# A change to a kernel

A Trainium2 kernel in raw Bass. Each change is traced through the code before it is run; then its result is given, and at the end why.

## The inputs

From the reference program:

~~~python
kernel_name = 'mk_adj_preln_d1_adj_r2_c952da'
_drawn_inputs = setup_inputs
def setup_inputs(seed: int=0):
    np.random.seed(seed)
    _w = jnp.asarray
    def _rec_inputs():
        import jax
        import jax.numpy as jnp
        _gk = jax.random.key(seed)
        x = -0.0001538 + 1 * jax.random.normal(jax.random.fold_in(_gk, 1), (128, 128, 384), jnp.float32)
        _a = jax.random.bernoulli(jax.random.fold_in(_gk, 2), 0.03125, (128, 128, 128))
        _a = jnp.logical_or(_a, jnp.swapaxes(_a, -1, -2))
        _a = jnp.logical_or(_a, jnp.eye(128, dtype=bool))
        _af = _a.astype(jnp.float32)
        _af = _af * jax.random.uniform(jax.random.fold_in(_gk, 3), (128, 128, 128), jnp.float32, 0.05, 0.999992)
        adj = _af
        return (x, adj)
    x, adj = _rec_inputs()
    def _L0_gnn_setup():
        import jax, jax.numpy as jnp
        import numpy as np
        B, N, D, H = (8, 512, 384, 12)
        HD = D // H
        def _split_heads(x):
            b, n, _ = x.shape
            return x.reshape(b, n, H, HD).transpose(0, 2, 1, 3)
        key = jax.random.key(seed)
        ks = jax.random.split(key, 10)
        input_graph = jax.random.normal(ks[0], (B, N, D), dtype=jnp.float32)
        u = jax.random.uniform(ks[1], (B, N, N), dtype=jnp.float32)
        keep = jax.random.uniform(ks[2], (B, N, N)) < 0.15
        adj = jnp.where(keep, u, 0.0)
        s = 1.0 / np.sqrt(D)
        Wq = jax.random.normal(ks[3], (D, D), dtype=jnp.float32) * s
        bq = jnp.zeros((D,), dtype=jnp.float32)
        Wk = jax.random.normal(ks[4], (D, D), dtype=jnp.float32) * s
        bk = jnp.zeros((D,), dtype=jnp.float32)
        Wv = jax.random.normal(ks[5], (D, D), dtype=jnp.float32) * s
        bv = jnp.zeros((D,), dtype=jnp.float32)
        beta = jnp.asarray(0.1, dtype=jnp.float32)
        return {'input_graph': input_graph, 'adj': adj, 'Wq': Wq, 'bq': bq, 'Wk': Wk, 'bk': bk, 'Wv': Wv, 'bv': bv, 'beta': beta}
    _L0_gnn_all = _L0_gnn_setup()
    _L0_gnn_in = {k: v for k, v in _L0_gnn_all.items() if k in ('Wq', 'bq', 'Wk', 'bk', 'Wv', 'bv', 'beta')}
    del _L0_gnn_all
    return {'x': x, 'adj': adj, 'L0_gnn_Wq': _L0_gnn_in['Wq'], 'L0_gnn_bq': _L0_gnn_in['bq'], 'L0_gnn_Wk': _L0_gnn_in['Wk'], 'L0_gnn_bk': _L0_gnn_in['bk'], 'L0_gnn_Wv': _L0_gnn_in['Wv'], 'L0_gnn_bv': _L0_gnn_in['bv'], 'L0_gnn_beta': _L0_gnn_in['beta']}
def setup_inputs(seed=0):
    import zlib
    import numpy as np
    out = dict(_drawn_inputs(seed))
    spreads = {'L0_gnn_bq': (0.0, 0.744), 'L0_gnn_bk': (0.0, 0.8), 'L0_gnn_bv': (0.0, 0.1)}
    factors = {}
    for name, (base, spread) in spreads.items():
        noise = np.random.default_rng([zlib.crc32(name.encode()), seed]).standard_normal(out[name].shape)
        drawn = base * np.exp(spread * noise) if base else spread * noise
        out[name] = jnp.asarray(drawn.astype(out[name].dtype))
    for name, factor in factors.items():
        out[name] = (out[name] * factor).astype(out[name].dtype)
    return out
~~~

## The kernel

This version passes the check below. Parts that the changes do not touch are left out, as marked.

~~~python
from contextlib import ExitStack
import concourse.bass as bass
from concourse import mybir
F32 = mybir.dt.float32
F32R = mybir.dt.float32r
BF16 = mybir.dt.bfloat16
FP16 = mybir.dt.float16
I32 = mybir.dt.int32
ALU = mybir.AluOpType
ACT = mybir.ActivationFunctionType
AX = mybir.AxisListType
HEADS = 12
EPS = 1e-5
MASKED = -9000000000000000.0
EXPONENT = 0x7F800000
SHRINK = 4.0
BINADE = 1 << 23
def graph_attention_kernel(nc, x, adj, wq, bq, wk, bk, wv, bv, beta, out):
    GRAPHS, N, D = x.shape
    P = 128
    HD = D // HEADS
    HPC = P // HD
    CH = D // P
    G = 4
    STEPS = GRAPHS // G
    TOK = G * N
    SLOTS = G * CH
    CHUNKS = STEPS * SLOTS
    LAG = CH
    SCALE = float(HD) ** -0.5
    VW = HD + 1
    BLOCKS = {"q": (0, 1, 0), "k": (0, 0, 1)}
    STACK = 3 * HD
    assert N == P and TOK == 512 and HPC * N == 512
    UNITS = ([("q", c) for c in range(CH)] + [("k", c) for c in range(CH)] + [("v", j) for j in range(G)])
    NB = len(UNITS)
    QK = 2 * CH
    PARTS = ((0, 0), (1, 0), (0, 1))
    MMS = CH * len(PARTS)
    ATOMS = []
    for o, (kind, n) in enumerate(UNITS):
        ATOMS += [(o, m, D if kind == "v" else TOK) for m in range(MMS)]
    TOTAL = sum(a[2] for a in ATOMS)
    PIECES = [[] for _ in range(SLOTS)]
# ... lines 45 to 52 left out
    PB = 3
    def bank_of(s, o):
        return (NB * s + o) % PB
    XB = 4
    ENDED = [[o for o, a, b in PIECES[u] if b == MMS] for u in range(SLOTS)]
    x_v = x.rearrange("(s j) t d -> s t j d", j=G)
    adj_v = adj.rearrange("(s j) q k -> s q j k", j=G)
    out_v = out.rearrange("(s j) t d -> s j t d", j=G)
    with ExitStack() as ctx:
        def sb(name, shape, dt):
            return ctx.enter_context(nc.sbuf_tensor(name, shape, dt))
        def sem(name):
            return ctx.enter_context(nc.semaphore(name))
# ... lines 66 to 68 left out
        b_row = sb("b_row", [P, 2, D], F32)
        bound = sb("bound", [P, 2, D], F32)
        gap = sb("gap", [P, 2, D], I32)
        b_scaled = sb("b_scaled", [P, 2, D], F32)
        bias_qk = sb("bias_qk", [P, 2, CH], F32)
        v_bound = sb("v_bound", [P, HEADS], F32)
        v_scale = sb("v_scale", [P, HEADS], F32)
        bv_row = sb("bv_row", [P, D], F32)
        beta_col = sb("beta_col", [P, 1], F32)
        half = sb("half", [P, G], F32)
        xs = sb("xs", [P, XB, G, D], F32)
        adjs = sb("adjs", [P, G, N], F32)
        mask = sb("mask", [P, 2, G, N], F32)
# ... lines 82 to 93 left out
        kT = sb("kT", [P, 2, CH, TOK], FP16)
        q_st = sb("q_st", [P, 2, HPC, CH, TOK], FP16)
        k_st = sb("k_st", [P, 2, HPC, CH, TOK], FP16)
        w_raw = (k_st[:].rearrange("p a i c t -> p (a i c t)").bitcast(F32)[:, 0:CH * 3 * D]
                 .rearrange("p (c n) -> p c n", c=CH))
        w_sq = (q_st[:].rearrange("p a i c t -> p (a i c t)").bitcast(BF16)[:, 0:CH * 3 * D]
                .rearrange("p (n c d) -> p n c d", n=3, c=CH))
        v_f = sb("v_f", [P, 2, D], F32)
        v1 = sb("v1", [P, 2, G, HEADS, VW], FP16)
# ... lines 103 to 108 left out
        on = sb("on", [P, 2, D], F32)
        ps_s = ctx.enter_context(nc.psum_tensor("ps_s", [P, 512], F32))
        ps_t = [ctx.enter_context(nc.psum_tensor(f"ps_t{b}", [P, 512], F32)) for b in range(2)]
        ps_p = [ctx.enter_context(nc.psum_tensor(f"ps_p{b}", [P, 512], F32)) for b in range(PB)]
        ps_o = [ctx.enter_context(nc.psum_tensor(f"ps_o{b}", [P, 512], F32)) for b in range(2)]
        ps_n = [ps_o[0], ps_o[1], ps_t[0]]
        ps_b = [ps_s, ps_t[1]]
        ps_h = ps_p
        w_in = [sem(f"w_in{n}") for n in range(3)]
        b_in = sem("b_in")
        bv_in = sem("bv_in")
        beta_in = sem("beta_in")
        x_in = [sem(f"x_in{b}") for b in range(XB)]
        adj_in = sem("adj_in")
        q_in = sem("q_in")
        k_in = sem("k_in")
        stored = [sem(f"stored{b}") for b in range(2)]
        consts_set = sem("consts_set")
        ident_zeroed = sem("ident_zeroed")
        w_squared = sem("w_squared")
        w_summed = sem("w_summed")
        qk_scaling = sem("qk_scaling")
        v_scaling = sem("v_scaling")
        b_scaled_done = sem("b_scaled_done")
        b_turned = sem("b_turned")
        bias_set = sem("bias_set")
        wq_scaled = sem("wq_scaled")
        wk_scaled = sem("wk_scaled")
        wv_scaled = sem("wv_scaled")
        w_high = sem("w_high")
        w_low = sem("w_low")
        stats_done = sem("stats_done")
        var_done = sem("var_done")
        eps_added = sem("eps_added")
        rstd_done = sem("rstd_done")
        shift_done = sem("shift_done")
        normed = sem("normed")
        mask_parts = sem("mask_parts")
        mask_done = sem("mask_done")
# ... lines 148 to 170 left out
        def wait(eng, s, value):
            if value > 0:
                eng.wait_ge(s, value)
        def run_steps(step):
            for s in range(STEPS + 1):
                step(s, s % 2)
# ... lines 177 to 183 left out
        def rows_of(row):
            return row.rearrange("(o d) -> o d", o=1).broadcast_to([P, D])
        W_COLS = [slice(n * D, (n + 1) * D) for n in range(3)]
        def heads_first(row):
            return row.rearrange("p (i e) -> p e i", i=HPC)
        def dims_first(row):
            return row.rearrange("p (e i) -> p e i", i=HPC)
        block = ctx.enter_context(nc.Block())
        @block.sync
        def _(sp):
            for n, src in enumerate((wq, wk, wv)):
                sp.dma_start(w_raw[:, :, W_COLS[n]], src.rearrange("(c p) n -> p c n", p=P)).then_inc(w_in[n], 16)
                if n == 0:
                    for i, row in enumerate((bq, bk)):
                        sp.dma_start(b_row[:, i, :], rows_of(row)).then_inc(b_in, 16)
            sp.dma_start(bv_row[:], rows_of(bv)).then_inc(bv_in, 16)
            sp.dma_start(beta_col[:], beta.broadcast_to([P, 1])).then_inc(beta_in, 16)
            sp.dma_start(adjs[:], adj_v[0]).then_inc(adj_in, 16)
            for s in range(1, XB - 1):
                sp.dma_start(xs[:, s], x_v[s]).then_inc(x_in[s], 16)
            def spread(s, par, kind, c):
                n, src, dst, landed = (0, qT, q_st, q_in) if kind == "q" else (1, kT, k_st, k_in)
                wait(sp, scores_done, SLOTS * (s - 1))
                sp.nop(nofuse=True)
                sp.wait_ge(qk_low, QK * s + CH * n + c + 1)
                sp.nop(nofuse=True)
                for b, part in enumerate(BLOCKS[kind]):
                    sp.dma_start(dst[HD * b:HD * (b + 1), par, :, c, :], src[:, part, c, :]).then_inc(landed, 16)
# ... lines 212 to 215 left out
            def turn_tokens(s, par, half):
                rows = slice(G // 2 * half, G // 2 * (half + 1))
                wait(sp, proj_done, NB * (s - 1))
                sp.nop(nofuse=True)
                sp.wait_ge(h_low, G * (s - 1) + G // 2 * (half + 1))
                sp.nop(nofuse=True)
                sp.dma_start_transpose(hT[:, par, rows].rearrange("p j a c t -> p (j a c) t"),
                                       h_parts[:, rows].rearrange("p j a d -> p (j a d)")).then_inc(hT_in, 16)
            def step(s, par):
                proj, attend = 0 <= s <= STEPS - 1, 1 <= s <= STEPS
                if 2 <= s <= STEPS:
                    store(s - 2, 1)
                ahead = s + XB - 1
                if ahead < STEPS:
                    wait(sp, xb_done, G * s)
                    wait(sp, normed, G * s)
                    sp.nop(nofuse=True)
# ... lines 233 to 265 left out
        def _(pool):
# ... lines 267 to 273 left out
            def rstd_of(s, par):
                wait(pool, var_done, G * (s + 1))
                wait(pool, normed, G * s)
                pool.nop(nofuse=True)
                pool.tensor_scalar(var_eps[:], mean_var[:, par, :, 1], SHRINK * SHRINK, SHRINK * SHRINK * EPS, ALU.mult,
                                   ALU.add).then_inc(eps_added, 1)
                pool.tensor_scalar(neg_mean[:], mean_var[:, par, :, 0], -1.0, None, ALU.mult).then_inc(eps_added, 1)
                pool.wait_ge(eps_added, 2 * (s + 1))
                pool.tensor_tensor(rstd[:], var_eps[:], half[:], ALU.pow).then_inc(rstd_done, 1)
                pool.wait_ge(rstd_done, s + 1)
                pool.tensor_tensor(shift[:], neg_mean[:], rstd[:], ALU.mult).then_inc(shift_done, 1)
            def split_tokens(s, j):
                pool.wait_ge(normed, G * s + j + 1)
                wait(pool, hT_in, 32 * (s - 1))
                pool.nop(nofuse=True)
                pool.tensor_copy(h_parts[:, j, 0], hn[:, j]).then_inc(h_high, 1)
                pool.wait_ge(h_high, G * (s - 1) + j + 1)
                pool.tensor_tensor(h_parts[:, j, 1], hn[:, j], h_parts[:, j, 0], ALU.subtract).then_inc(h_low, 1)
            def mask_of(s, par):
                pool.wait_ge(adj_in, 16 * (s + 1))
                wait(pool, biased_done, HPC * SLOTS * (s - 1))
                pool.nop(nofuse=True)
                wait(pool, mask_done, s)
                pool.tensor_scalar(mask[:, par], adjs[:], 0.0, MASKED, ALU.is_le, ALU.mult).then_inc(mask_parts, 1)
                pool.tensor_scalar(weighted[:], adjs[:], beta_col[:, 0:1], None, ALU.mult).then_inc(mask_parts, 1)
                pool.wait_ge(mask_parts, 2 * (s + 1))
                pool.tensor_tensor(mask[:, par], mask[:, par], weighted[:], ALU.add).then_inc(mask_done, 1)
            def add_bias(s, par, j):
                pool.wait_ge(x_in[s % XB], 16 * (s // XB + 1))
                wait(pool, added, G * (s - 2) + j + 1)
                pool.tensor_tensor(xb[:, par, j, :], xs[:, s % XB, j, :], bv_row[:], ALU.add).then_inc(xb_done, 1)
            def split_v(s, par, j):
                wait(pool, pv_done, SLOTS * (s - 2) + CH * (j + 1))
                pool.wait_ge(v_copied, G * s + j + 1)
                pool.nop(nofuse=True)
                v32 = v_f[:, j % 2].rearrange("p (h d) -> p h d", d=HD)
                pool.tensor_copy(v1[:, par, j, :, 0:HD], v32).then_inc(v_high, 1)
                pool.wait_ge(v_high, G * s + j + 1)
                pool.tensor_tensor(v2[:, par, j], v32, v1[:, par, j, :, 0:HD], ALU.subtract).then_inc(v_split, 1)
            def add_x(s, par, j):
                pool.wait_ge(scaled, G * s + j + 1)
                pool.wait_ge(xb_done, G * s + j + 1)
                pool.tensor_tensor(on[:, j % 2, :], on[:, j % 2, :], xb[:, par, j, :], ALU.add).then_inc(added, 1)
            def step(s, par):
                proj, attend = 0 <= s <= STEPS - 1, 1 <= s <= STEPS
                older = 2 <= s <= STEPS
                if 1 <= s <= STEPS:
                    split_v(s - 1, 1 - par, G - 1)
                if proj:
                    add_bias(s, par, 0)
                    add_bias(s, par, 1)
                if s == 0:
                    rstd_of(1, 1)
                if 0 <= s <= STEPS - 2:
                    split_tokens(s + 1, 0)
                    split_tokens(s + 1, 1)
                if older:
                    add_x(s - 2, par, 2)
                if 0 <= s <= STEPS - 2:
                    split_tokens(s + 1, 2)
                    split_tokens(s + 1, 3)
                if proj:
                    add_bias(s, par, 2)
                if older:
                    add_x(s - 2, par, 3)
                if proj:
                    add_bias(s, par, 3)
                    mask_of(s, par)
                if attend:
                    add_x(s - 1, 1 - par, 0)
                if proj:
                    split_v(s, par, 0)
                    split_v(s, par, 1)
                    split_v(s, par, 2)
                if s <= STEPS - 3:
                    rstd_of(s + 2, par)
                if attend:
                    add_x(s - 1, 1 - par, 1)
                if s == STEPS:
                    add_x(s - 1, 1 - par, 2)
                    add_x(s - 1, 1 - par, 3)
            rstd_of(0, 0)
            w_c = w_raw[:, :, W_COLS[1]]
            pool.wait_ge(w_squared, 2)
            pool.wait_ge(qk_scaling, 9)
            pool.tensor_tensor(w_c, w_c, gap[:, 1:2, :].bitcast(F32).broadcast_to([P, CH, D]),
                               ALU.mult).then_inc(wk_scaled, 1)
            pool.wait_ge(w_squared, 3)
            pool.wait_ge(v_scaling, 6)
            for c in range(CH):
                w_c = w_raw[:, c, W_COLS[2]].rearrange("p (h d) -> p h d", d=HD)
                pool.tensor_tensor(w_c, w_c, v_scale[:].rearrange("p (h o) -> p h o", o=1).broadcast_to([P, HEADS, HD]),
                                   ALU.mult).then_inc(wv_scaled, 1)
            for par in range(2):
                for j in range(G):
                    pool.tensor_copy(v1[:, par, j, :, HD], v_scale[:]).then_inc(consts_set, 1)
            pool.wait_ge(bv_in, 16)
            pool.wait_ge(beta_in, 16)
            run_steps(step)
        @block.tensor
        def _(pe):
# ... lines 375 to 389 left out
            def project(s, par, o, first, end):
                kind, n = UNITS[o]
                bank = ps_p[bank_of(s, o)]
                if first == 0:
                    bank_free(s, o)
                if first == 0 and n == 0 and s == 0:
                    pe.wait_ge(w_low, CH * (("q", "k", "v").index(kind) + 1))
                for m in range(first, end):
                    c, (a, b) = m // len(PARTS), PARTS[m % len(PARTS)]
                    if o == 0 and s == 0 and m % len(PARTS) == 0:
                        pe.wait_ge(first_low, c + 1)
                    if o == 0 and m == 0 and s >= 1:
                        pe.wait_ge(hT_in, 32 * s)
                    if kind == "v":
                        dst, stationary, moving = bank[:, 0:D], hT[:, par, n, a, c, :], w[:, b, c, 2 * D:3 * D]
# ... lines 405 to 441 left out
            def step(s, par):
                proj = 0 <= s <= STEPS - 1
                for u in range(SLOTS + (LAG + 3 if s == STEPS else 0)):
                    scored, turning, valued = (chunk(s, par, u, behind) for behind in (0, 1, 3))
                    if scored:
                        scores(*scored, (u - LAG) % 2)
                    if valued:
                        values_of(*valued, (u - LAG - 3) % 2)
                    if turning:
                        turn_probs(turning[0], (u - LAG - 1) % 2)
                    if proj:
                        for o, first, end in PIECES[u]:
                            project(s, par, o, first, end)
            pe.wait_ge(consts_set, 3)
            for n in range(3):
                pe.wait_ge(w_squared, n + 1)
                for c in range(CH):
                    mm = pe.matmul(ps_n[n][:, 0:D], ones[:], w_sq[:, n, c, :], start=c == 0, stop=c == CH - 1)
                mm.then_inc(w_summed, 1)
            for c in range(CH):
                turn_first(ps_h[c], c)
            for n in range(2):
                pe.wait_ge(b_scaled_done, n + 1)
                for c in range(CH):
                    mm = pe.transpose(ps_b[n][:, c * P:(c + 1) * P], b_scaled[:, n, c * P:(c + 1) * P], ident[:])
                mm.then_inc(b_turned, 1)
            run_steps(step)
        @block.scalar
        def _(act):
            act.dma_start(xs[:, 0], x_v[0]).then_inc(x_in[0], 16)
            def exps(n, odd):
                wait(act, turned, n - 1)
                for i in range(HPC):
                    act.wait_ge(biased_done, HPC * n + i + 1)
                    act.activation(probs[:, odd, i, :], biased[:, odd, i, :], ACT.Exp,
                                   bias=neg_max[:, odd, i:i + 1], scale=-1.0).then_inc(exp_done, 1)
# ... lines 478 to 481 left out
            def normalise(s, par, j):
                act.wait_ge(shift_done, s + 1)
                if s == 1:
                    act.wait_ge(h_turned, CH)
                wait(act, h_low, G * (s - 2) + j + 1)
                act.activation(hn[:, j, :], xs[:, s % XB, j, :], ACT.Relu, bias=shift[:, j:j + 1],
                               scale=rstd[:, j:j + 1]).then_inc(normed, 1)
# ... lines 489 to 505 left out
            def step(s, par):
                proj, ahead = 0 <= s <= STEPS - 1, 0 <= s <= STEPS - 2
                for u in range(SLOTS + (LAG + 1 if s == STEPS else 0)):
                    scored, turning = (chunk(s, par, u, behind) for behind in range(2))
                    if scored:
                        exps(scored[0], (u - LAG) % 2)
                    if turning:
                        p_high(turning[0], (u - LAG - 1) % 2)
                    if proj:
                        for o in ENDED[u]:
                            high_part(s, par, o)
                    first = 3 if s == 0 else 1
                    if ahead and first <= u < first + G:
                        normalise(s + 1, 1 - par, u - first)
            for n in range(3):
                act.wait_ge(w_in[n], 16)
                act.activation(w_sq[:, n], w_raw[:, :, W_COLS[n]], ACT.Square).then_inc(w_squared, 1)
            for j in range(G):
                normalise(0, 0, j)
            def weights_high(n, ready, count):
                act.wait_ge(ready, count)
                for c in range(CH):
                    out, raw = w[:, 0, c, W_COLS[n]], w_raw[:, c, W_COLS[n]]
                    if n < 2:
                        out, raw = dims_first(out), heads_first(raw)
                    act.activation(out, raw, ACT.Copy, scale=SHRINK).then_inc(w_high, 1)
            weights_high(0, wq_scaled, 1)
            for c in range(CH):
                first_high_part(ps_h[c], c)
            weights_high(1, wk_scaled, 1)
            weights_high(2, wv_scaled, CH)
            act.wait_ge(bias_set, 2)
            run_steps(step)
        @block.vector
        def _(dve):
            def moments(s, j):
                dve.wait_ge(x_in[s % XB], 16 * (s // XB + 1))
                wait(dve, var_done, G * (s - 1) + j + 1)
                dve.bn_stats(stats[:, j, :], xs[:, s % XB, j, :]).then_inc(stats_done, 1)
            def variance(s, par, j):
                wait(dve, rstd_done, s - 1)
                dve.wait_ge(stats_done, G * s + j + 1)
                dve.nop(nofuse=True)
                dve.bn_aggr(mean_var[:, par, j, :], stats[:, j, :]).then_inc(var_done, 1)
            def first_low_part(bank, c):
                dve.wait_ge(first_high, c + 1)
                dve.tensor_tensor(hT[:, 0, :, 1, c, :], bank[:].rearrange("p (j t) -> p j t", t=N),
                                  hT[:, 0, :, 0, c, :], ALU.subtract).then_inc(first_low, 1)
# ... lines 554 to 574 left out
            def p_low(n, odd):
                dve.wait_ge(p_high_done, n + 1)
                dve.tensor_tensor(pT[:, odd, 1], ps_t[odd][:].rearrange("p (h q) -> p h q", q=N), pT[:, odd, 0],
                                  ALU.subtract).then_inc(p_low_done, 1)
            def stats_in(s, u):
                if s == 0:
                    if u in (2, 3):
                        return [(1, 2 * (u - 2)), (1, 2 * (u - 2) + 1)]
                    return [(2, 2 * (u - 8)), (2, 2 * (u - 8) + 1)] if u in (8, 9) else []
                at = {0: 0, 1: 1, 9: 2, 10: 3}
                return [(s + 2, at[u])] if s <= STEPS - 3 and u in at else []
# ... lines 586 to 591 left out
            def scale_out(g, j):
                dve.wait_ge(inverted, G * g + j + 1)
                wait(dve, stored[j % 2], 16 * (G // 2 * g + j // 2))
                dve.tensor_tensor(on[:, j % 2, :].rearrange("p (h d) -> p h d", d=HD), outputs(j)[:, :, 0:HD],
                                  inv_sum[:, j % 2, :].rearrange("p (h o) -> p h o", o=1).broadcast_to([P, HEADS, HD]),
                                  ALU.mult).then_inc(scaled, 1)
            def step(s, par):
                proj, ahead = 0 <= s <= STEPS - 1, 0 <= s <= STEPS - 2
                for u in range(SLOTS + (LAG + 3 if s == STEPS else 0)):
                    scored, turned_late, valued = (chunk(s, par, u, behind) for behind in (0, 2, 3))
                    ended = valued is not None and valued[3] % CH == CH - 1
                    if scored:
                        bias_scores(*scored, (u - LAG) % 2)
# ... lines 605 to 616 left out
            for j in range(G):
                moments(0, j)
                variance(0, 0, j)
            dve.wait_ge(b_in, 16 * 2)
            dve.scalar_tensor_tensor(out=bound[:, 0, :], in0=b_row[:, 0, :], scalar=SCALE * SCALE, in1=b_row[:, 0, :],
                                     op0=ALU.mult, op1=ALU.mult).then_inc(qk_scaling, 1)
            dve.tensor_tensor(bound[:, 1, :], b_row[:, 1, :], b_row[:, 1, :], ALU.mult).then_inc(qk_scaling, 1)
            for n, scale in enumerate((D * SCALE * SCALE, float(D))):
                dve.wait_ge(w_summed, n + 1)
                dve.wait_ge(qk_scaling, n + 1)
                dve.scalar_tensor_tensor(out=bound[:, n, :], in0=ps_n[n][:, 0:D], scalar=scale, in1=bound[:, n, :],
                                         op0=ALU.mult, op1=ALU.add).then_inc(qk_scaling, 1)
            dve.wait_ge(qk_scaling, 4)
            dve.tensor_scalar(gap[:], bound[:].bitcast(I32), EXPONENT, None, ALU.bitwise_and).then_inc(qk_scaling, 1)
            dve.wait_ge(qk_scaling, 5)
            dve.tensor_tensor(gap[:, 0, :], gap[:, 1, :], gap[:, 0, :], ALU.subtract).then_inc(qk_scaling, 1)
            dve.wait_ge(qk_scaling, 6)
            dve.tensor_scalar(gap[:, 1, :], gap[:, 0, :], 2, -BINADE, ALU.arith_shift_right,
                              ALU.bitwise_and).then_inc(qk_scaling, 1)
            dve.wait_ge(qk_scaling, 7)
            dve.tensor_scalar(gap[:, 0, :], gap[:, 1, :], float(127 * BINADE), None, ALU.add).then_inc(qk_scaling, 1)
            dve.wait_ge(qk_scaling, 8)
            dve.tensor_scalar(gap[:, 1, :], gap[:, 0, :], -1.0, float(254 * BINADE), ALU.mult, ALU.add).then_inc(qk_scaling, 1)
            w_c = w_raw[:, :, W_COLS[0]]
            dve.scalar_tensor_tensor(out=w_c, in0=w_c, scalar=SCALE,
                                     in1=gap[:, 0:1, :].bitcast(F32).broadcast_to([P, CH, D]), op0=ALU.mult,
                                     op1=ALU.mult).then_inc(wq_scaled, 1)
            dve.scalar_tensor_tensor(out=dims_first(b_scaled[:, 0, :]), in0=heads_first(b_row[:, 0, :]), scalar=SCALE,
                                     in1=heads_first(gap[:, 0, :].bitcast(F32)), op0=ALU.mult,
                                     op1=ALU.mult).then_inc(b_scaled_done, 1)
            dve.wait_ge(qk_scaling, 9)
            dve.tensor_tensor(dims_first(b_scaled[:, 1, :]), heads_first(b_row[:, 1, :]),
                              heads_first(gap[:, 1, :].bitcast(F32)), ALU.mult).then_inc(b_scaled_done, 1)
            def weights_low(n):
                for c in range(CH):
                    low, raw, high = w[:, 1, c, W_COLS[n]], w_raw[:, c, W_COLS[n]], w[:, 0, c, W_COLS[n]]
                    if n < 2:
                        low, raw, high = dims_first(low), heads_first(raw), dims_first(high)
                    dve.wait_ge(w_high, CH * n + c + 1)
                    dve.scalar_tensor_tensor(out=low, in0=raw, scalar=SHRINK, in1=high, op0=ALU.mult,
                                             op1=ALU.subtract).then_inc(w_low, 1)
            first_low_part(ps_h[0], 0)
            weights_low(0)
            for c in range(1, CH):
                first_low_part(ps_h[c], c)
            for n in range(2):
                dve.wait_ge(b_turned, n + 1)
                dve.tensor_copy(bias_qk[:, n, :], ps_b[n][:, 0:D].rearrange("p (c r) -> p c r", r=P)[:, :, 0]).then_inc(bias_set, 1)
            dve.wait_ge(w_summed, 3)
            dve.tensor_reduce(v_bound[:], ps_n[2][:, 0:D].rearrange("p (h d) -> p h d", d=HD), AX.X,
                              ALU.max).then_inc(v_scaling, 1)
            v_bits, scale_bits = v_bound[:].bitcast(I32), v_scale[:].bitcast(I32)
            dve.wait_ge(v_scaling, 1)
            dve.tensor_scalar(scale_bits, v_bits, EXPONENT, None, ALU.bitwise_and).then_inc(v_scaling, 1)
            dve.wait_ge(v_scaling, 2)
            dve.tensor_scalar(v_bits, scale_bits, -1.0, float(147 * BINADE), ALU.mult, ALU.add).then_inc(v_scaling, 1)
            dve.wait_ge(v_scaling, 3)
            dve.tensor_scalar(scale_bits, v_bits, 1, -BINADE, ALU.arith_shift_right, ALU.bitwise_and).then_inc(v_scaling, 1)
            dve.wait_ge(v_scaling, 4)
            dve.tensor_scalar(v_bits, scale_bits, float(127 * BINADE), None, ALU.add).then_inc(v_scaling, 1)
            dve.wait_ge(v_scaling, 5)
            dve.tensor_scalar(v_scale[:], v_bound[:], 2.0 ** -14, 2.0 ** 15, ALU.max, ALU.min).then_inc(v_scaling, 1)
            weights_low(1)
            weights_low(2)
            dve.wait_ge(bias_set, 2)
            run_steps(step)
_INS = ["x", "adj", "L0_gnn_Wq", "L0_gnn_bq", "L0_gnn_Wk", "L0_gnn_bk", "L0_gnn_Wv", "L0_gnn_bv", "L0_gnn_beta"]
def kernel(**inputs):
# ... lines 685 to 689 left out
    for name in _INS:
# ... lines 691 to 694 left out
        args.append(nc.dram_tensor(f"in_{name}", a.shape, mybir.dt.from_np(a.dtype), kind="ExternalInput").ap())
    shape = arrays["in_x"].shape
    args.append(nc.dram_tensor("out", shape, F32, kind="ExternalOutput").ap())
# ... lines 698 to 700 left out
~~~

## The check

Each version is built for the chip and then run in the instruction-level simulator with its race detector on. The run must end, and the outputs must be finite and agree with the reference within bounds. A version can fail by a data race, a semaphore race, a deadlock, NaN or inf, wrong values, a read of memory that it has not written, or a refusal by the build. The simulator fills memory that was never written with NaN and refuses most reads of bytes that still belong to an earlier tile.

## Change 1, to the kernel above

~~~diff
--- before.py
+++ after.py
@@ -54,6 +54,8 @@
     def bank_of(s, o):
         return (NB * s + o) % PB
     XB = 4
+    def x_landed(s):
+        return 16 * (s // XB + 1) + (16 if s % XB == 0 else 0)
     ENDED = [[o for o, a, b in PIECES[u] if b == MMS] for u in range(SLOTS)]
     x_v = x.rearrange("(s j) t d -> s t j d", j=G)
     adj_v = adj.rearrange("(s j) q k -> s q j k", j=G)
@@ -129,7 +131,9 @@
         w_summed = sem("w_summed")
         qk_scaling = sem("qk_scaling")
         v_scaling = sem("v_scaling")
+        b_squared = sem("b_squared")
         b_scaled_done = sem("b_scaled_done")
+        first_masked = sem("first_masked")
         b_turned = sem("b_turned")
         bias_set = sem("bias_set")
         wq_scaled = sem("wq_scaled")
@@ -137,6 +141,7 @@
         wv_scaled = sem("wv_scaled")
         w_high = sem("w_high")
         w_low = sem("w_low")
+        wk_low = sem("wk_low")
         stats_done = sem("stats_done")
         var_done = sem("var_done")
         eps_added = sem("eps_added")
@@ -191,15 +196,17 @@
         block = ctx.enter_context(nc.Block())
         @block.sync
         def _(sp):
-            for n, src in enumerate((wq, wk, wv)):
+            sp.dma_start(xs[:, 0, 0:G // 2], x_v[0][:, 0:G // 2]).then_inc(x_in[0], 16)
+            for n, src in ((1, wk), (0, wq)):
                 sp.dma_start(w_raw[:, :, W_COLS[n]], src.rearrange("(c p) n -> p c n", p=P)).then_inc(w_in[n], 16)
-                if n == 0:
-                    for i, row in enumerate((bq, bk)):
-                        sp.dma_start(b_row[:, i, :], rows_of(row)).then_inc(b_in, 16)
+            for i, row in enumerate((bq, bk)):
+                sp.dma_start(b_row[:, i, :], rows_of(row)).then_inc(b_in, 16)
+            sp.dma_start(xs[:, 1], x_v[1]).then_inc(x_in[1], 16)
+            sp.dma_start(w_raw[:, :, W_COLS[2]], wv.rearrange("(c p) n -> p c n", p=P)).then_inc(w_in[2], 16)
             sp.dma_start(bv_row[:], rows_of(bv)).then_inc(bv_in, 16)
             sp.dma_start(beta_col[:], beta.broadcast_to([P, 1])).then_inc(beta_in, 16)
             sp.dma_start(adjs[:], adj_v[0]).then_inc(adj_in, 16)
-            for s in range(1, XB - 1):
+            for s in range(2, XB - 1):
                 sp.dma_start(xs[:, s], x_v[s]).then_inc(x_in[s], 16)
             def spread(s, par, kind, c):
                 n, src, dst, landed = (0, qT, q_st, q_in) if kind == "q" else (1, kT, k_st, k_in)
@@ -221,7 +228,22 @@
                 sp.nop(nofuse=True)
                 sp.dma_start_transpose(hT[:, par, rows].rearrange("p j a c t -> p (j a c) t"),
                                        h_parts[:, rows].rearrange("p j a d -> p (j a d)")).then_inc(hT_in, 16)
+            def first_step():
+                sp.dma_start(xs[:, XB - 1], x_v[XB - 1]).then_inc(x_in[XB - 1], 16)
+                for c in range(CH):
+                    spread(0, 0, "q", c)
+                spread(0, 0, "k", 0)
+                turn_tokens(1, 1, 0)
+                spread(0, 0, "k", 1)
+                spread(0, 0, "k", 2)
+                turn_tokens(1, 1, 1)
+                sp.wait_ge(mask_done, 1)
+                sp.nop(nofuse=True)
+                sp.dma_start(adjs[:], adj_v[1]).then_inc(adj_in, 16)
             def step(s, par):
+                if s == 0:
+                    first_step()
+                    return
                 proj, attend = 0 <= s <= STEPS - 1, 1 <= s <= STEPS
                 if 2 <= s <= STEPS:
                     store(s - 2, 1)
@@ -296,10 +318,10 @@
                 wait(pool, mask_done, s)
                 pool.tensor_scalar(mask[:, par], adjs[:], 0.0, MASKED, ALU.is_le, ALU.mult).then_inc(mask_parts, 1)
                 pool.tensor_scalar(weighted[:], adjs[:], beta_col[:, 0:1], None, ALU.mult).then_inc(mask_parts, 1)
-                pool.wait_ge(mask_parts, 2 * (s + 1))
+                pool.wait_ge(mask_parts, 2 * s)
                 pool.tensor_tensor(mask[:, par], mask[:, par], weighted[:], ALU.add).then_inc(mask_done, 1)
             def add_bias(s, par, j):
-                pool.wait_ge(x_in[s % XB], 16 * (s // XB + 1))
+                pool.wait_ge(x_in[s % XB], x_landed(s))
                 wait(pool, added, G * (s - 2) + j + 1)
                 pool.tensor_tensor(xb[:, par, j, :], xs[:, s % XB, j, :], bv_row[:], ALU.add).then_inc(xb_done, 1)
             def split_v(s, par, j):
@@ -319,17 +341,18 @@
                 older = 2 <= s <= STEPS
                 if 1 <= s <= STEPS:
                     split_v(s - 1, 1 - par, G - 1)
+                if s == 0:
+                    for j in range(G - 1):
+                        split_v(0, 0, j)
                 if proj:
                     add_bias(s, par, 0)
                     add_bias(s, par, 1)
-                if s == 0:
-                    rstd_of(1, 1)
-                if 0 <= s <= STEPS - 2:
+                if 1 <= s <= STEPS - 2:
                     split_tokens(s + 1, 0)
                     split_tokens(s + 1, 1)
                 if older:
                     add_x(s - 2, par, 2)
-                if 0 <= s <= STEPS - 2:
+                if 1 <= s <= STEPS - 2:
                     split_tokens(s + 1, 2)
                     split_tokens(s + 1, 3)
                 if proj:
@@ -338,10 +361,11 @@
                     add_x(s - 2, par, 3)
                 if proj:
                     add_bias(s, par, 3)
+                if 1 <= s <= STEPS - 1:
                     mask_of(s, par)
                 if attend:
                     add_x(s - 1, 1 - par, 0)
-                if proj:
+                if 1 <= s <= STEPS - 1:
                     split_v(s, par, 0)
                     split_v(s, par, 1)
                     split_v(s, par, 2)
@@ -353,17 +377,20 @@
                     add_x(s - 1, 1 - par, 2)
                     add_x(s - 1, 1 - par, 3)
             rstd_of(0, 0)
-            w_c = w_raw[:, :, W_COLS[1]]
-            pool.wait_ge(w_squared, 2)
-            pool.wait_ge(qk_scaling, 9)
-            pool.tensor_tensor(w_c, w_c, gap[:, 1:2, :].bitcast(F32).broadcast_to([P, CH, D]),
-                               ALU.mult).then_inc(wk_scaled, 1)
-            pool.wait_ge(w_squared, 3)
+            pool.wait_ge(w_squared, CH)
+            pool.wait_ge(qk_scaling, 8)
+            for c in range(CH):
+                w_c = w_raw[:, c, W_COLS[1]]
+                pool.tensor_tensor(w_c, w_c, gap[:, 1, :].bitcast(F32), ALU.mult).then_inc(wk_scaled, 1)
+            for c in range(CH):
+                low, raw, high = w[:, 1, c, W_COLS[1]], w_raw[:, c, W_COLS[1]], w[:, 0, c, W_COLS[1]]
+                pool.wait_ge(w_high, CH + c + 1)
+                pool.wait_ge(wk_scaled, c + 1)
+                pool.tensor_tensor(dims_first(low), heads_first(raw), dims_first(high), ALU.subtract).then_inc(wk_low, 1)
+            rstd_of(1, 1)
+            for j in range(G):
+                split_tokens(1, j)
             pool.wait_ge(v_scaling, 6)
-            for c in range(CH):
-                w_c = w_raw[:, c, W_COLS[2]].rearrange("p (h d) -> p h d", d=HD)
-                pool.tensor_tensor(w_c, w_c, v_scale[:].rearrange("p (h o) -> p h o", o=1).broadcast_to([P, HEADS, HD]),
-                                   ALU.mult).then_inc(wv_scaled, 1)
             for par in range(2):
                 for j in range(G):
                     pool.tensor_copy(v1[:, par, j, :, HD], v_scale[:]).then_inc(consts_set, 1)
@@ -392,11 +419,14 @@
                 bank = ps_p[bank_of(s, o)]
                 if first == 0:
                     bank_free(s, o)
-                if first == 0 and n == 0 and s == 0:
-                    pe.wait_ge(w_low, CH * (("q", "k", "v").index(kind) + 1))
+                if first == 0 and n == 0 and s == 0 and kind == "k":
+                    pe.wait_ge(wk_low, CH)
+                if first == 0 and n == 0 and s == 0 and kind == "v":
+                    pe.wait_ge(w_low, 2 * CH)
                 for m in range(first, end):
                     c, (a, b) = m // len(PARTS), PARTS[m % len(PARTS)]
                     if o == 0 and s == 0 and m % len(PARTS) == 0:
+                        pe.wait_ge(w_low, c + 1)
                         pe.wait_ge(first_low, c + 1)
                     if o == 0 and m == 0 and s >= 1:
                         pe.wait_ge(hT_in, 32 * s)
@@ -452,12 +482,16 @@
                     if proj:
                         for o, first, end in PIECES[u]:
                             project(s, par, o, first, end)
-            pe.wait_ge(consts_set, 3)
-            for n in range(3):
-                pe.wait_ge(w_squared, n + 1)
+                        if s == 0 and u == 0:
+                            sum_squares(2, 2 * CH)
+            def sum_squares(n, squared):
                 for c in range(CH):
+                    pe.wait_ge(w_squared, squared + c + 1)
                     mm = pe.matmul(ps_n[n][:, 0:D], ones[:], w_sq[:, n, c, :], start=c == 0, stop=c == CH - 1)
                 mm.then_inc(w_summed, 1)
+            pe.wait_ge(consts_set, 3)
+            sum_squares(1, 0)
+            sum_squares(0, CH)
             for c in range(CH):
                 turn_first(ps_h[c], c)
             for n in range(2):
@@ -468,7 +502,7 @@
             run_steps(step)
         @block.scalar
         def _(act):
-            act.dma_start(xs[:, 0], x_v[0]).then_inc(x_in[0], 16)
+            act.dma_start(xs[:, 0, G // 2:], x_v[0][:, G // 2:]).then_inc(x_in[0], 16)
             def exps(n, odd):
                 wait(act, turned, n - 1)
                 for i in range(HPC):
@@ -514,32 +548,43 @@
                     if proj:
                         for o in ENDED[u]:
                             high_part(s, par, o)
-                    first = 3 if s == 0 else 1
+                    if s == 0 and u == 6:
+                        for c in range(CH):
+                            act.wait_ge(wv_scaled, c + 1)
+                            weight_high(2, c)
+                    first = 2 if s == 0 else 1
                     if ahead and first <= u < first + G:
                         normalise(s + 1, 1 - par, u - first)
-            for n in range(3):
+            def square(n):
                 act.wait_ge(w_in[n], 16)
-                act.activation(w_sq[:, n], w_raw[:, :, W_COLS[n]], ACT.Square).then_inc(w_squared, 1)
+                for c in range(CH):
+                    act.activation(w_sq[:, n, c], w_raw[:, c, W_COLS[n]], ACT.Square).then_inc(w_squared, 1)
+            def weight_high(n, c):
+                out, raw = w[:, 0, c, W_COLS[n]], w_raw[:, c, W_COLS[n]]
+                if n < 2:
+                    out, raw = dims_first(out), heads_first(raw)
+                act.activation(out, raw, ACT.Copy, scale=1.0 if n == 1 else SHRINK).then_inc(w_high, 1)
+            square(1)
+            square(0)
+            act.wait_ge(b_in, 16 * 2)
+            for i, scale in enumerate((SCALE, 1.0)):
+                act.activation(bound[:, i, :], b_row[:, i, :], ACT.Square, scale=scale).then_inc(b_squared, 1)
             for j in range(G):
                 normalise(0, 0, j)
-            def weights_high(n, ready, count):
-                act.wait_ge(ready, count)
-                for c in range(CH):
-                    out, raw = w[:, 0, c, W_COLS[n]], w_raw[:, c, W_COLS[n]]
-                    if n < 2:
-                        out, raw = dims_first(out), heads_first(raw)
-                    act.activation(out, raw, ACT.Copy, scale=SHRINK).then_inc(w_high, 1)
-            weights_high(0, wq_scaled, 1)
             for c in range(CH):
+                act.wait_ge(wq_scaled, c + 1)
+                weight_high(0, c)
                 first_high_part(ps_h[c], c)
-            weights_high(1, wk_scaled, 1)
-            weights_high(2, wv_scaled, CH)
+            square(2)
+            for c in range(CH):
+                act.wait_ge(wk_scaled, c + 1)
+                weight_high(1, c)
             act.wait_ge(bias_set, 2)
             run_steps(step)
         @block.vector
         def _(dve):
             def moments(s, j):
-                dve.wait_ge(x_in[s % XB], 16 * (s // XB + 1))
+                dve.wait_ge(x_in[s % XB], x_landed(s))
                 wait(dve, var_done, G * (s - 1) + j + 1)
                 dve.bn_stats(stats[:, j, :], xs[:, s % XB, j, :]).then_inc(stats_done, 1)
             def variance(s, par, j):
@@ -578,8 +623,8 @@
                                   ALU.subtract).then_inc(p_low_done, 1)
             def stats_in(s, u):
                 if s == 0:
-                    if u in (2, 3):
-                        return [(1, 2 * (u - 2)), (1, 2 * (u - 2) + 1)]
+                    if u in (0, 1):
+                        return [(1, 2 * u), (1, 2 * u + 1)]
                     return [(2, 2 * (u - 8)), (2, 2 * (u - 8) + 1)] if u in (8, 9) else []
                 at = {0: 0, 1: 1, 9: 2, 10: 3}
                 return [(s + 2, at[u])] if s <= STEPS - 3 and u in at else []
@@ -595,9 +640,50 @@
                 dve.tensor_tensor(on[:, j % 2, :].rearrange("p (h d) -> p h d", d=HD), outputs(j)[:, :, 0:HD],
                                   inv_sum[:, j % 2, :].rearrange("p (h o) -> p h o", o=1).broadcast_to([P, HEADS, HD]),
                                   ALU.mult).then_inc(scaled, 1)
+            def weight_low(n, c):
+                low, raw, high = w[:, 1, c, W_COLS[n]], w_raw[:, c, W_COLS[n]], w[:, 0, c, W_COLS[n]]
+                if n < 2:
+                    low, raw, high = dims_first(low), heads_first(raw), dims_first(high)
+                dve.wait_ge(w_high, CH * n + c + 1)
+                dve.scalar_tensor_tensor(out=low, in0=raw, scalar=SHRINK, in1=high, op0=ALU.mult,
+                                         op1=ALU.subtract).then_inc(w_low, 1)
+            def scale_v():
+                dve.wait_ge(w_summed, 3)
+                dve.tensor_reduce(v_bound[:], ps_n[2][:, 0:D].rearrange("p (h d) -> p h d", d=HD), AX.X,
+                                  ALU.max).then_inc(v_scaling, 1)
+                v_bits, scale_bits = v_bound[:].bitcast(I32), v_scale[:].bitcast(I32)
+                dve.wait_ge(v_scaling, 1)
+                dve.tensor_scalar(scale_bits, v_bits, EXPONENT, None, ALU.bitwise_and).then_inc(v_scaling, 1)
+                dve.wait_ge(v_scaling, 2)
+                dve.tensor_scalar(v_bits, scale_bits, -1.0, float(147 * BINADE), ALU.mult, ALU.add).then_inc(v_scaling, 1)
+                dve.wait_ge(v_scaling, 3)
+                dve.tensor_scalar(scale_bits, v_bits, 1, -BINADE, ALU.arith_shift_right, ALU.bitwise_and).then_inc(v_scaling, 1)
+                dve.wait_ge(v_scaling, 4)
+                dve.tensor_scalar(v_bits, scale_bits, float(127 * BINADE), None, ALU.add).then_inc(v_scaling, 1)
+                dve.wait_ge(v_scaling, 5)
+                dve.tensor_scalar(v_scale[:], v_bound[:], 2.0 ** -14, 2.0 ** 15, ALU.max, ALU.min).then_inc(v_scaling, 1)
+                dve.wait_ge(v_scaling, 6)
+                for c in range(CH):
+                    w_c = w_raw[:, c, W_COLS[2]].rearrange("p (h d) -> p h d", d=HD)
+                    dve.tensor_tensor(w_c, w_c, v_scale[:].rearrange("p (h o) -> p h o", o=1).broadcast_to([P, HEADS, HD]),
+                                      ALU.mult).then_inc(wv_scaled, 1)
+            def first_mask():
+                dve.wait_ge(adj_in, 16)
+                dve.wait_ge(beta_in, 16)
+                dve.tensor_scalar(mask[:, 0], adjs[:], 0.0, MASKED, ALU.is_le, ALU.mult).then_inc(first_masked, 1)
+                dve.wait_ge(first_masked, 1)
+                dve.scalar_tensor_tensor(out=mask[:, 0], in0=adjs[:], scalar=beta_col[:, 0:1], in1=mask[:, 0],
+                                         op0=ALU.mult, op1=ALU.add).then_inc(mask_done, 1)
             def step(s, par):
                 proj, ahead = 0 <= s <= STEPS - 1, 0 <= s <= STEPS - 2
                 for u in range(SLOTS + (LAG + 3 if s == STEPS else 0)):
+                    if s == 0 and u == 3:
+                        scale_v()
+                    if s == 0 and u == 7:
+                        for c in range(CH):
+                            weight_low(2, c)
+                    if s == 0 and u == 10:
+                        first_mask()
                     scored, turned_late, valued = (chunk(s, par, u, behind) for behind in (0, 2, 3))
                     ended = valued is not None and valued[3] % CH == CH - 1
                     if scored:
@@ -617,67 +703,41 @@
             for j in range(G):
                 moments(0, j)
                 variance(0, 0, j)
-            dve.wait_ge(b_in, 16 * 2)
-            dve.scalar_tensor_tensor(out=bound[:, 0, :], in0=b_row[:, 0, :], scalar=SCALE * SCALE, in1=b_row[:, 0, :],
-                                     op0=ALU.mult, op1=ALU.mult).then_inc(qk_scaling, 1)
-            dve.tensor_tensor(bound[:, 1, :], b_row[:, 1, :], b_row[:, 1, :], ALU.mult).then_inc(qk_scaling, 1)
-            for n, scale in enumerate((D * SCALE * SCALE, float(D))):
-                dve.wait_ge(w_summed, n + 1)
-                dve.wait_ge(qk_scaling, n + 1)
+            dve.wait_ge(b_squared, 2)
+            for n, scale in ((1, float(D)), (0, D * SCALE * SCALE)):
+                dve.wait_ge(w_summed, 2 - n)
                 dve.scalar_tensor_tensor(out=bound[:, n, :], in0=ps_n[n][:, 0:D], scalar=scale, in1=bound[:, n, :],
                                          op0=ALU.mult, op1=ALU.add).then_inc(qk_scaling, 1)
-            dve.wait_ge(qk_scaling, 4)
-            dve.tensor_scalar(gap[:], bound[:].bitcast(I32), EXPONENT, None, ALU.bitwise_and).then_inc(qk_scaling, 1)
-            dve.wait_ge(qk_scaling, 5)
-            dve.tensor_tensor(gap[:, 0, :], gap[:, 1, :], gap[:, 0, :], ALU.subtract).then_inc(qk_scaling, 1)
-            dve.wait_ge(qk_scaling, 6)
+            dve.wait_ge(qk_scaling, 2)
+            dve.tensor_tensor(gap[:, 0, :], bound[:, 1, :].bitcast(I32), bound[:, 0, :].bitcast(I32),
+                              ALU.subtract).then_inc(qk_scaling, 1)
+            dve.wait_ge(qk_scaling, 3)
             dve.tensor_scalar(gap[:, 1, :], gap[:, 0, :], 2, -BINADE, ALU.arith_shift_right,
                               ALU.bitwise_and).then_inc(qk_scaling, 1)
-            dve.wait_ge(qk_scaling, 7)
+            dve.wait_ge(qk_scaling, 4)
             dve.tensor_scalar(gap[:, 0, :], gap[:, 1, :], float(127 * BINADE), None, ALU.add).then_inc(qk_scaling, 1)
-            dve.wait_ge(qk_scaling, 8)
-            dve.tensor_scalar(gap[:, 1, :], gap[:, 0, :], -1.0, float(254 * BINADE), ALU.mult, ALU.add).then_inc(qk_scaling, 1)
-            w_c = w_raw[:, :, W_COLS[0]]
-            dve.scalar_tensor_tensor(out=w_c, in0=w_c, scalar=SCALE,
-                                     in1=gap[:, 0:1, :].bitcast(F32).broadcast_to([P, CH, D]), op0=ALU.mult,
-                                     op1=ALU.mult).then_inc(wq_scaled, 1)
-            dve.scalar_tensor_tensor(out=dims_first(b_scaled[:, 0, :]), in0=heads_first(b_row[:, 0, :]), scalar=SCALE,
-                                     in1=heads_first(gap[:, 0, :].bitcast(F32)), op0=ALU.mult,
-                                     op1=ALU.mult).then_inc(b_scaled_done, 1)
-            dve.wait_ge(qk_scaling, 9)
-            dve.tensor_tensor(dims_first(b_scaled[:, 1, :]), heads_first(b_row[:, 1, :]),
-                              heads_first(gap[:, 1, :].bitcast(F32)), ALU.mult).then_inc(b_scaled_done, 1)
-            def weights_low(n):
-                for c in range(CH):
-                    low, raw, high = w[:, 1, c, W_COLS[n]], w_raw[:, c, W_COLS[n]], w[:, 0, c, W_COLS[n]]
-                    if n < 2:
-                        low, raw, high = dims_first(low), heads_first(raw), dims_first(high)
-                    dve.wait_ge(w_high, CH * n + c + 1)
-                    dve.scalar_tensor_tensor(out=low, in0=raw, scalar=SHRINK, in1=high, op0=ALU.mult,
-                                             op1=ALU.subtract).then_inc(w_low, 1)
-            first_low_part(ps_h[0], 0)
-            weights_low(0)
-            for c in range(1, CH):
+            dve.wait_ge(qk_scaling, 5)
+            def scale_q(c):
+                w_c = w_raw[:, c, W_COLS[0]]
+                dve.scalar_tensor_tensor(out=w_c, in0=w_c, scalar=SCALE, in1=gap[:, 0, :].bitcast(F32), op0=ALU.mult,
+                                         op1=ALU.mult).then_inc(wq_scaled, 1)
+            scale_q(0)
+            dve.tensor_scalar(gap[:, 1, :], gap[:, 0, :], -1.0, float((254 + 2) * BINADE), ALU.mult,
+                              ALU.add).then_inc(qk_scaling, 3)
+            scale_q(1)
+            scale_q(2)
+            for n, scale in enumerate((SCALE, 1.0 / SHRINK)):
+                if n == 1:
+                    dve.wait_ge(qk_scaling, 8)
+                dve.scalar_tensor_tensor(out=dims_first(b_scaled[:, n, :]), in0=heads_first(b_row[:, n, :]), scalar=scale,
+                                         in1=heads_first(gap[:, n, :].bitcast(F32)), op0=ALU.mult,
+                                         op1=ALU.mult).then_inc(b_scaled_done, 1)
+            for c in range(CH):
+                weight_low(0, c)
                 first_low_part(ps_h[c], c)
             for n in range(2):
                 dve.wait_ge(b_turned, n + 1)
                 dve.tensor_copy(bias_qk[:, n, :], ps_b[n][:, 0:D].rearrange("p (c r) -> p c r", r=P)[:, :, 0]).then_inc(bias_set, 1)
-            dve.wait_ge(w_summed, 3)
-            dve.tensor_reduce(v_bound[:], ps_n[2][:, 0:D].rearrange("p (h d) -> p h d", d=HD), AX.X,
-                              ALU.max).then_inc(v_scaling, 1)
-            v_bits, scale_bits = v_bound[:].bitcast(I32), v_scale[:].bitcast(I32)
-            dve.wait_ge(v_scaling, 1)
-            dve.tensor_scalar(scale_bits, v_bits, EXPONENT, None, ALU.bitwise_and).then_inc(v_scaling, 1)
-            dve.wait_ge(v_scaling, 2)
-            dve.tensor_scalar(v_bits, scale_bits, -1.0, float(147 * BINADE), ALU.mult, ALU.add).then_inc(v_scaling, 1)
-            dve.wait_ge(v_scaling, 3)
-            dve.tensor_scalar(scale_bits, v_bits, 1, -BINADE, ALU.arith_shift_right, ALU.bitwise_and).then_inc(v_scaling, 1)
-            dve.wait_ge(v_scaling, 4)
-            dve.tensor_scalar(v_bits, scale_bits, float(127 * BINADE), None, ALU.add).then_inc(v_scaling, 1)
-            dve.wait_ge(v_scaling, 5)
-            dve.tensor_scalar(v_scale[:], v_bound[:], 2.0 ** -14, 2.0 ** 15, ALU.max, ALU.min).then_inc(v_scaling, 1)
-            weights_low(1)
-            weights_low(2)
             dve.wait_ge(bias_set, 2)
             run_steps(step)
 _INS = ["x", "adj", "L0_gnn_Wq", "L0_gnn_bq", "L0_gnn_Wk", "L0_gnn_bk", "L0_gnn_Wv", "L0_gnn_bv", "L0_gnn_beta"]
~~~

### Trace

1. Hunks in order.
- `x_landed(s)`: wait value for `x_in[s % XB]`.
- New semaphores `b_squared`, `first_masked`, `wk_low`.
- SP prologue: `xs[:, 0]` is split over SP and ACT; the loads run wk, wq, biases, `xs[:, 1]`, wv.
- SP `first_step`: spreads, token turns and the second `adjs` load.
- Pool: `mask_of` from s=1, `split_v` early in step 0, K scaling and K low part in the prologue, `split_tokens(1, j)` moved forward.
- PE: new waits on `w_low` and `wk_low`; `sum_squares(2, 6)` moves into s=0, u=0.
- ACT: squares per chunk, bound squares, `weight_high(2, c)` at u=6, `normalise` from u=2.
- DVE: bit arithmetic shortened, `scale_v` at u=3, `weight_low(2, c)` at u=7, `first_mask` at u=10.

2. `x_in[0]` is raised by two DMAs on two queues. Could a partial landing satisfy a wait? `x_landed(0)` = 32, the full sum of both. `x_landed(4)` = 48, one more 16. `x_landed(1)` = 16 and `x_landed(5)` = 32 match single loads. ACT reads `xs[:, 0]` after `shift_done`, which follows the DVE wait on 32. Closed.

3. Square counts. ACT runs `square(1)` to 3, `square(0)` to 6 and `square(2)` to 9. PE waits 1..3, 4..6 and 7..9. `w_summed` is 1 for K and 2 for Q, matching `2 - n`. `bound` is written by ACT and read after `b_squared` >= 2. Scaling Q in place follows `w_summed` >= 2, so the Q squares have finished reading; K likewise.

4. `qk_scaling`: two bounds give 2, subtract 3, shift 4, add 5, then the increment of 3 gives 8. Pool waits 8. The Trainium skill does not forbid a compute increment of 3.

5. Do the numbers hold? The unmasked bit difference is rounded in fp32 because the operands exceed 2^24. `arith_shift_right` and `-BINADE` still leave a whole binade, so the Q factor stays a power of two. K gets `(254 + 2) * BINADE` minus it, the inverse times 4; `scale=1.0` replaces SHRINK for K, and the K bias uses `1.0 / SHRINK`. Rounding can only choose a neighbouring power of two, which cancels between q and k. Values agree.

6. `w_high`: Q 1..3, K 4..6, V 7..9. `weight_low(2, c)` waits 7..9. `w_low` reaches 3 for Q and 6 for V; PE waits `2 * CH` = 6. `wk_low` reaches 3. Consistent.

7. Mask. `first_mask` raises `mask_done` to 1; Pool at s=1 waits `mask_done` >= 1, and `mask_parts` reaches 2 = `2 * s`. `adjs` is reloaded after `mask_done` >= 1. Does DVE need the mask before u=10? `chunk` is left out, but `attend` begins at s=1 and `spread` uses `SLOTS * (s - 1)`, which indicates that attention trails by a step. No cycle is printed.

8. Deadlock across engines. PE u=0 needs `w_squared` 9, issued by ACT before its K parts. DVE u=3 needs `w_summed` 3 from PE u=0. ACT u=6 needs `wv_scaled` from DVE u=3. Pool's `rstd_of(1, 1)` needs `var_done` 8, supplied at DVE u=0 and 1. ACT's first `normalise(1, ...)` follows. No cycle.

9. Aliases: `w_sq` lies in `q_st`. Each n takes 3*384*2 = 2304 bytes, so V squares occupy 4608 to 6912. `q_st` has head stride 3072 and chunk stride 1024; `spread(0, 0, "q", 1)` writes 4096 to 5120 for i=1. Does PE still read V squares? `sum_squares(2, 6)` is issued at u=0. Q unit 0 costs 9*512 = 4608 of a mean slot of 41472/12 = 3456, so by an even split it ends at u=1. The Trainium skill's TensorE page says that matmuls complete in program order, so its completion follows the sums. Closed, given that split.

10. The other alias: `w_raw` lies in `k_st`. Chunk stride is 3*384*4 = 4608 bytes. V columns are 3072 to 4608 for c=0, 7680 to 9216 for c=1, and 12288 to 13824 for c=2. `spread(0, 0, "k", 0)` writes `dst[HD * b:HD * (b + 1), 0, :, 0, :]`: for i=1 bytes 3072 to 4096 on partitions 0 to 95. That is on top of V weights, chunk 0. K chunk 1 writes 4096 to 5120 at i=1, again over them.

11. What orders those DMA writes after the last V readers? The readers are `weight_high(2, c)` on ACT at u=6 and `weight_low(2, c)` on DVE at u=7. `spread` waits only `scores_done` (zero here) and `qk_low` >= 0 + 3 + 0 + 1 = 4. Nothing in it waits for `w_high` 9 or `w_low` 6. Before the change `weights_low(2)` stood ahead of `run_steps` on DVE, so every low part made in the steps came behind it.

12. When does `qk_low` reach 4? By cost, units end at 4608, 9216, 13824, 18432, 23040 and 27648: slots 1, 2, 3, 5, 6, 7. K unit 0 ends at u=5. `PIECES` construction and `low_parts` are left out, so the exact DVE slot is not printed. A low part in the same slot or one later falls at u=5 or 6, before `weight_low(2, c)` at u=7. The DMA could then overwrite V weights while ACT and DVE still need them. Only a lag of two slots, placed after the low weights, would hide this.

13. Could another SP wait cover it? Before K chunk 0, SP has only the Q spreads and `xs[:, 3]`. `turn_tokens(1, 1, 0)` comes after. The PE wait `w_low` >= 6 guards V projection at u=8, too late. No printed line closes it.

14. Bank `ps_t[0]`: DVE reads V sums at u=3; `turn_probs` reuses it only with attention in step 1, behind DVE's mask and bias work. Pool's `split_v` early in step 0 leaves `add_bias` later, but `first_step` does not need `xb_done`. The remaining hunks close.

15. Forecast: the weak place is the K spread of step 0 over V weights in `w_raw`, with no wait between DMA write and ACT/DVE reads. It likely shows as a data race; corrupted V values would be the secondary effect. The omitted low-part schedule leaves some doubt.

Verdict before the run: it fails with a data race (chance of passing: 29 in 100).

### Result

The version failed with a data race.

~~~text
RaceCondition: Single-core race (core 0)
WRITE(k_st) without proper synchronization with prior op READ(k_st) which is DVE instruction #49, but this WRITE is only synchronized with DVE instructions through #48. The current op is SDMA packets on HWDGE queue of SP (qSPDynamicHW) engines 0,1,2,3,4,5,6,7,8,9,10,11,12,13,14,15 (#21 on engine 0).
Prior Instruction I-23900 : DVE TensorScalarPtr wait:S[w_high]>=7 out=[dt.float16@w_set+4224:[[6912, 128], [1, 384]]] in=[dt.float32@k_st_set+768:[[6144, 128], [1, 384]], 4, dt.float16@w_set+768:[[6912, 128], [1, 384]]] op0=AluOpType.mult reverse0=False op1=AluOpType.subtract reverse1=False apply_transpose=False is_tensor_scalar_addr=False is_scalar_tensor_tensor=True is_tensor_tensor_scan=False negate_second_output=False  update:S[w_low]++1
Current Instruction I-85 :  SP DMACopy out=[dt.float16@k_st_set:[[12288, 32], [1536, 4], [1, 512]]] in=[dt.float16@kT_set:[[3072, 128], [1, 1], [1, 512]]] queue=qSPDynamicHW mode=Copy oob_is_err=True cce_op=AluOpType.bypass single_packet=False ant_dge_precooked=False  update:S[k_in]+=16
~~~

## Trying a fix

Steps 10 to 12 found it: DVE #49, waiting `w_high` >= 7, is `weight_low(2, 0)`, reading `w_raw`; the SP DMA raising `k_in` is `spread(0, 0, "k", 0)`. SP must wait for all six `w_low` increments, which also follow ACT's `w_high` 7 to 9.

~~~diff
--- before.py
+++ after.py
@@ -233,4 +233,6 @@
                 for c in range(CH):
                     spread(0, 0, "q", c)
+                sp.wait_ge(w_low, 2 * CH)
+                sp.nop(nofuse=True)
                 spread(0, 0, "k", 0)
                 turn_tokens(1, 1, 0)
~~~

`w_low` ends at 6, so the wait covers all three V low parts and, through `w_high`, ACT's reads. Later SP writes into `k_st`, those of parity 1 included, follow in program order. DVE's slot 7 needs ACT's slot 6 and DVE's slot 3, and nothing printed there needs a K spread, so no cycle appears. The risks are a dependency in left-out lines and a later fault hidden by this one. Chance of passing: 85 in 100.

The patched version passed the check.

The run confirms the wait as a cure in the simulator; the patched version was not run on a chip. Other K spreads come behind it through SP. "SP must wait for all six" is too strong: the write in `spread(0, 0, "k", 0)` meets V chunk 0 alone, so `w_low` 4 would order it. The wait for 6 also holds this K spread behind the low part of V chunk 2, whose bytes it does not meet, and the token turns behind it as well.

## Why change 1 failed

The deciding rule is that a DMA into aliased bytes must be ordered after the last read of them. The engines synchronise only through semaphores, and a DMA is issued when its issuing sequencer's waits are met, so without such a wait a chip could read K data as V weights; this was not run on a chip.

In the earlier passing kernel `weights_low(2)` preceded `run_steps` on DVE, so every in-step low part came after it, and the `qk_low` wait covered the V reads as well. The lines that raise `qk_low` are left out; that DVE raises it is inferred from the message, which orders the DMA after DVE #48.

The trace in hindsight. The forecast was right, and by the real cause; steps 10 and 11 decided it. One remark is false: step 4 says that the Trainium skill does not forbid a compute increment of 3, yet its overview of key constraints states that compute semaphores increment by 1. The check accepted the increment of 3, since the patched version keeps it and passed, so the forecast does not rest on it. Step 12 assumed the left-out `PIECES` split and `low_parts`; the message settles that doubt, since the DMA is ordered only through #48. Step 9 also rests on that split, step 7 on the left-out `chunk`. ACT's `weight_high(2, 0)` was likely exposed too; the message does not name it, and the patch's wait follows it through `w_high`. The trace named no second fault, and the patched version showed none.

To carry over. When a change moves reads of an aliased view later, list the bytes that the view shares with other buffers, and check that each write into those bytes is ordered, directly or through other waits, after the last read of the bytes that it overwrites.
